# Guard-key block-diagonal build on the Pool engine: full-partition instructions with half-masked per-partition scalars, and the constants that feed them

A Trainium2 kernel in raw Bass for eight cores, reviewed for correctness before it was run.

## The reference

~~~python
import numpy as np
import jax
import jax.numpy as jnp
def _softmax(x, axis=-1):
    return jax.nn.softmax(x, axis=axis)
def _gelu(x):
    return jax.nn.gelu(x, approximate=True)
def _silu(x):
    return jax.nn.silu(x)
def _sigmoid(x):
    return jax.nn.sigmoid(x)
def _layernorm(x, axis=-1, eps=1e-5):
    m = jnp.mean(x, axis=axis, keepdims=True)
    v = jnp.var(x, axis=axis, keepdims=True)
    return (x - m) / jnp.sqrt(v + eps)
def _scatter_add(tgt, idx, src, axis=0):
    return tgt.at[idx].add(src)
def _segment_sum(src, seg, n):
    return jax.ops.segment_sum(src, seg, n)
kernel_name = 'mk_seq_postln_d1_jaxref_1024_7b060e'
def setup_inputs(seed: int = 0):
    np.random.seed(seed)
    _w = jnp.asarray
    def _L0_attn_setup():
        import jax, jax.numpy as jnp
        import numpy as np
        import math
        B, S, E, H = (2, 2048, 1024, 16)
        D = E // H
        WINDOW = 512
        EPS = 1e-05
        def _layernorm(x, gamma, beta):
            mu = jnp.mean(x, axis=-1, keepdims=True)
            var = jnp.var(x, axis=-1, keepdims=True)
            return (x - mu) * jax.lax.rsqrt(var + EPS) * gamma + beta
        key = jax.random.key(seed)
        ks = jax.random.split(key, 5)
        return {'x': jax.random.normal(ks[0], (B, S, E), jnp.float32), 'W_qkv': jax.random.normal(ks[1], (E, 3 * E), jnp.float32) * E ** (-0.5), 'b_qkv': jax.random.normal(ks[2], (3 * E,), jnp.float32) * 0.02, 'q_gamma': jnp.ones((D,), jnp.float32), 'q_beta': jnp.zeros((D,), jnp.float32), 'k_gamma': jnp.ones((D,), jnp.float32), 'k_beta': jnp.zeros((D,), jnp.float32), 'W_out': jax.random.normal(ks[3], (E, E), jnp.float32) * E ** (-0.5), 'b_out': jax.random.normal(ks[4], (E,), jnp.float32) * 0.02}
    _L0_attn_in = _L0_attn_setup()
    def _L0_ffn_setup():
        import jax, jax.numpy as jnp
        import numpy as np
        EPS_RMS = 1e-06
        EPS_ACT = 1e-05
        def simple_rms_norm(x):
            ms = jnp.mean(jnp.square(x), axis=-1, keepdims=True)
            return x * jax.lax.rsqrt(ms + EPS_RMS)
        def activation_quant(x):
            absmax = jnp.max(jnp.abs(jax.lax.stop_gradient(x)), axis=-1, keepdims=True)
            scale = 127.0 / jnp.clip(absmax, EPS_ACT, None)
            q = jnp.clip(jnp.round(x * scale), -128.0, 127.0) / scale
            return x + jax.lax.stop_gradient(q - x)
        key = jax.random.key(seed)
        k1, k2, k3 = jax.random.split(key, 3)
        B, S, D_IN, D_OUT = (8, 8192, 1024, 1024)
        x = jax.random.normal(k1, (B, S, D_IN), dtype=jnp.float32)
        w_int8 = jax.random.randint(k2, (D_OUT, D_IN), -128, 128, dtype=jnp.int32)
        weight_scale = jnp.float32(127.0 / 0.06)
        bias = jax.random.normal(k3, (D_OUT,), dtype=jnp.float32) * 0.01
        return {'x': x, 'w_int8': w_int8, 'weight_scale': weight_scale, 'bias': bias}
    _L0_ffn_in = _L0_ffn_setup()
    _d = {
        "L0_attn_x": _L0_attn_in["x"],
        "L0_attn_W_qkv": _L0_attn_in["W_qkv"],
        "L0_attn_b_qkv": _L0_attn_in["b_qkv"],
        "L0_attn_q_gamma": _L0_attn_in["q_gamma"],
        "L0_attn_q_beta": _L0_attn_in["q_beta"],
        "L0_attn_k_gamma": _L0_attn_in["k_gamma"],
        "L0_attn_k_beta": _L0_attn_in["k_beta"],
        "L0_attn_W_out": _L0_attn_in["W_out"],
        "L0_attn_b_out": _L0_attn_in["b_out"],
        "L0_ffn_w_int8": _L0_ffn_in["w_int8"],
        "L0_ffn_weight_scale": _L0_ffn_in["weight_scale"],
        "L0_ffn_bias": _L0_ffn_in["bias"],
    }
    _x0 = _d["L0_attn_x"]
    _d["L0_attn_x"] = jax.random.normal(jax.random.fold_in(jax.random.key(seed), 1), (8, 2048, 1024), dtype=_x0.dtype)
    del _x0
    return _d
def reference(L0_attn_x, L0_attn_W_qkv, L0_attn_b_qkv, L0_attn_q_gamma, L0_attn_q_beta, L0_attn_k_gamma, L0_attn_k_beta, L0_attn_W_out, L0_attn_b_out, L0_ffn_w_int8, L0_ffn_weight_scale, L0_ffn_bias):
    def _L0_attn_ref(x, W_qkv, b_qkv, q_gamma, q_beta, k_gamma, k_beta, W_out, b_out):
        import jax, jax.numpy as jnp
        import numpy as np
        import math
        B, S, E, H = (2, 2048, 1024, 16)
        D = E // H
        WINDOW = 512
        EPS = 1e-05
        def _layernorm(x, gamma, beta):
            mu = jnp.mean(x, axis=-1, keepdims=True)
            var = jnp.var(x, axis=-1, keepdims=True)
            return (x - mu) * jax.lax.rsqrt(var + EPS) * gamma + beta
        b, s, e = x.shape
        qkv = (x @ W_qkv + b_qkv).reshape(b, s, 3, H, D).transpose(2, 0, 3, 1, 4)
        q, k, v = (qkv[0], qkv[1], qkv[2])
        q = _layernorm(q, q_gamma, q_beta)
        k = _layernorm(k, k_gamma, k_beta)
        scores = jnp.einsum('bhqd,bhkd->bhqk', q, k) / math.sqrt(D)
        row = jnp.arange(s)[:, None]
        col = jnp.arange(s)[None, :]
        masked = (col > row) | (row - col >= WINDOW)
        scores = jnp.where(masked[None, None], -jnp.inf, scores)
        attn = jax.nn.softmax(scores, axis=-1)
        out = jnp.einsum('bhqk,bhkd->bhqd', attn, v)
        out = out.transpose(0, 2, 1, 3).reshape(b, s, e)
        return out @ W_out + b_out
    def _L0_ffn_ref(x, w_int8, weight_scale, bias):
        import jax, jax.numpy as jnp
        import numpy as np
        EPS_RMS = 1e-06
        EPS_ACT = 1e-05
        def simple_rms_norm(x):
            ms = jnp.mean(jnp.square(x), axis=-1, keepdims=True)
            return x * jax.lax.rsqrt(ms + EPS_RMS)
        def activation_quant(x):
            absmax = jnp.max(jnp.abs(jax.lax.stop_gradient(x)), axis=-1, keepdims=True)
            scale = 127.0 / jnp.clip(absmax, EPS_ACT, None)
            q = jnp.clip(jnp.round(x * scale), -128.0, 127.0) / scale
            return x + jax.lax.stop_gradient(q - x)
        w_deq = w_int8.astype(jnp.float32) * (1.0 / weight_scale) * weight_scale ** 0 * weight_scale
        w_deq = w_int8.astype(jnp.float32) * weight_scale
        x_norm = simple_rms_norm(x)
        x_q = activation_quant(x_norm)
        return jnp.einsum('bsd,od->bso', x_q, w_deq) + bias
    x = L0_attn_x
    x = _layernorm(x + _L0_attn_ref(x, L0_attn_W_qkv, L0_attn_b_qkv, L0_attn_q_gamma, L0_attn_q_beta, L0_attn_k_gamma, L0_attn_k_beta, L0_attn_W_out, L0_attn_b_out), axis=-1)
    x = _layernorm(x + _L0_ffn_ref(x, L0_ffn_w_int8, L0_ffn_weight_scale, L0_ffn_bias), axis=-1)
    return x
~~~

## The kernel before

This version failed with a data race:

~~~text
RaceCondition: Serialization hazard (Pool instruction with Q7 core 4 reading SBUF partitions 64-79 then Pool instruction with Q7 core 0 reading SBUF partitions 64-79): the earlier instruction is Pool instruction #18 and engine Pool is only synchronized with Pool instructions through #17 when the current instruction issues; two Q7 cores both reading, or both writing, the same 16 SBUF partitions at the same time can corrupt data and hang the Pool engine (seen on trn2 hardware). Make the Pool engine wait for the earlier instruction's completion before it issues the current one.
Earlier instruction:
I-6560 :  PL TensorTensor out=[dt.bfloat16@sqq_set:[[512, 128], [1, 512]]] in=[dt.bfloat16@zbq_set:[[512, 128], [1, 512]], dt.bfloat16@zbq_set:[[512, 128], [1, 512]]] op=AluOpType.mult  update:S[sq_ready]++1
Current instruction:
I-6564 :  PL TensorScalarPtr out=[dt.bfloat16@bd_set+32832:[[512, 64], [1, 63]]] in=[dt.bfloat16@kT_set+524288:[[8192, 64], [1, 63]], dt.float32@cv_s_set+2050:[[32, 64], [1, 1]], dt.float32@hv_set+514:[[8, 64], [1, 1]]] op0=AluOpType.mult reverse0=False op1=AluOpType.add reverse1=False apply_transpose=False is_tensor_scalar_addr=False is_scalar_tensor_tensor=False is_tensor_tensor_scan=False negate_second_output=False 
~~~

~~~python
import numpy as np
import ml_dtypes
import contextlib
import concourse.bass as bass
import concourse.mybir as mybir
from concourse.bass_utils import run_bass_kernel_spmd
F32 = mybir.dt.float32
BF16 = mybir.dt.bfloat16
I32 = mybir.dt.int32
AF = mybir.ActivationFunctionType
ALU = mybir.AluOpType
AX = mybir.AxisListType
BF16NP = ml_dtypes.bfloat16
S = 2048
E = 1024
H = 16
D = 64
NT = S // 128
NG = NT // 4
NP = NG * 8
ALPHA = 0.5
MAGIC = 12582912.0
NKEY = 63
FIRST, LAST = -4, 42
U_R4 = ([(4, 0, 0, 4)], "diag0")
U_R3 = ([(3, 0, 0, 4)], "far3")
U_R20 = ([(2, 0, 0, 3), (0, 384, 0, 1)], "far23")
U_R57 = ([(5, 0, 1, 3), (7, 384, 3, 1)], "diag03")
U_R16 = ([(1, 0, 0, 2), (6, 256, 2, 2)], "far1diag2")
U_R6 = ([(6, 256, 2, 2)], "diag2")
def units(g):
    return [U_R4, U_R57, U_R6] if g == 0 else [U_R4, U_R3, U_R20, U_R57, U_R16]
def base(p):
    return 3 * p if p < 8 else 24 + 5 * (p - 8)
def pv_units(s, j):
    out = []
    if 0 <= s < NP:
        out += [(s, i) for i in {3: [0, 1], 4: [2]}.get(j, [])]
    if 8 <= s - 1 < NP:
        out += [(s - 1, i) for i in {0: [3], 1: [4]}.get(j, [])]
    return out
def proj_tile(s):
    g, c = s // 8 - 1, s % 8
    return 4 * g + c - 1 if 1 <= c <= 4 and 0 <= g < NG else None
def ffn_tile(s):
    t = proj_tile(s - 4)
    return t
def chunk(s):
    return s + 4 if 0 <= s + 4 < NP else None
def v_unit(s):
    v = s + 4
    return (v // 8, v % 4, v % 8 // 4) if 0 <= v < NP else None
def build_nc():
    nc = bass.Bass("TRN2", target_bir_lowering=False)
    def dram(n, shape, dt_=F32):
        return nc.dram_tensor(n, shape, dt_, kind="ExternalInput").ap()
    d_x = dram("x", [S, E])
    d_xT = dram("xT", [NG, 128, 8, 512])
    d_wqk = dram("wqk", [8, 128, 8, 256])
    d_wv = dram("wv", [128, 8, E])
    d_wo = dram("wo", [128, 8, E])
    d_w8 = dram("w8", [128, 8, E], I32)
    d_cv = dram("cv", [128, 32])
    d_bo = dram("bo", [128, E])
    d_fb = dram("fb", [128, E])
    d_cb = dram("cb", [128, 896], BF16)
    d_pc = dram("pc", [128, 128])
    d_out = nc.dram_tensor("out", [S, E], F32, kind="ExternalOutput").ap()
    st = contextlib.ExitStack()
    with st:
        def sb(n, s, dt_):
            return st.enter_context(nc.sbuf_tensor(n, s, dt_)).ap()
        def ps(n, s, dt_):
            return st.enter_context(nc.psum_tensor(n, s, dt_)).ap()
        def sem(n):
            return st.enter_context(nc.semaphore(n))
        wqk = sb("wqk_s", [128, 8 * 8 * 256], BF16).rearrange("p (c k n) -> p c k n", k=8, n=256)
        wv = sb("wv_s", [128, 8 * E], BF16).rearrange("p (k n) -> p k n", n=E)
        wo = sb("wo_s", [128, 8 * E], BF16).rearrange("p (k n) -> p k n", n=E)
        wf = sb("wf_s", [128, 8 * E], BF16).rearrange("p (k n) -> p k n", n=E)
        xT = [sb("xT%d" % i, [128, 8 * 512], BF16).rearrange("p (k n) -> p k n", n=512)
              for i in range(2)]
        kT = sb("kT", [128, 8 * 1024], BF16).rearrange("p (c n) -> p c n", n=1024)
        qa = [sb("qa%d" % i, [128, 8 * 512], BF16).rearrange("p (c n) -> p c n", n=512)
              for i in range(2)]
        vt = sb("vt", [128, 8 * 8 * 192], BF16).rearrange("p (t c n) -> p t c n", c=8, n=192)
        pT = [sb("pT%d" % i, [128, 1024], BF16) for i in range(4)]
        xh_all = sb("xh", [128, 4 * E], F32)
        xh = [xh_all[:, i * E:(i + 1) * E] for i in range(4)]
        wst = [xh_all[:, i * 2048:(i + 1) * 2048] for i in range(2)]
        q8 = [sb("q8_%d" % i, [128, E], BF16) for i in range(2)]
        q8T = [sb("q8T%d" % i, [128, E], BF16) for i in range(2)]
        zb = [sb("zb%s" % n, [128, 512], BF16) for n in "qk"]
        sq = [sb("sq%s" % n, [128, 512], BF16) for n in "qk"]
        lnv = sb("lnv", [128, 1024], F32)
        nrm = sb("nrm", [128, 512], BF16)
        q8s = sb("q8s", [128, 512], BF16)
        bd = sb("bd", [128, 512], BF16)
        crep = sb("crep", [128, 512], BF16)
        rec = sb("rec", [128, 512], F32)
        qtmp = sb("qtmp", [128, 512], F32)
        bo = sb("bo_s", [128, E], BF16)
        fb = sb("fb_s", [128, E], BF16)
        cb = sb("cb_s", [128, 896], BF16)
        ident, id32, blk, masks = cb[:, 0:128], cb[:, 128:256], cb[:, 256:384], cb[:, 384:896]
        pc = crep.bitcast(F32)[:, 0:128]
        cv = sb("cv_s", [128, 32], F32)
        hv = sb("hv", [128, 8], F32)
        bqk = sb("bqk", [128, 16], F32)
        wmean = [sb("wmean%d" % i, [128, 32], F32) for i in range(2)]
        gmax = sb("gmax", [128, 8], F32)
        stats = [sb("stats%d" % i, [128, 32], F32) for i in range(4)]
        gq8, bq8, kap, eps5, eps6 = [hv[:, i:i + 1] for i in range(5)]
        gk, wsr = cv[:, 2:3], cv[:, 4:5]
        bvr = q8T[0].rearrange("p (k n) -> p k n", n=128)
        sc = [ps("sc%d" % i, [128, 1024], F32) for i in range(2)]
        ov = [ps("ov%d" % i, [128, 512], F32) for i in range(2)]
        d0 = ps("d0", [128, 512], F32)
        d1 = ps("d1", [128, 512], F32)
        d1b = d1.bitcast(BF16)
        s_const = sem("const_in")
        s_wst = [sem("wst_in%d" % i) for i in range(2)]
        s_xT = [sem("xT_in%d" % i) for i in range(2)]
        s_wv, s_wo, s_w8, s_rep = sem("wv_in"), sem("wo_in"), sem("w8_in"), sem("rep_in")
        s_xh = [sem("xh_in%d" % i) for i in range(4)]
        s_o = [sem("out_done%d" % i) for i in range(4)]
        s_bmm = sem("bias_mm")
        s_z = sem("z_done")
        s_var = sem("var_done")
        s_gd = sem("guard_done")
        s_C = sem("shift_done")
        s_V = sem("v_done")
        s_S = sem("scores_done")
        s_pv = sem("pv_done")
        s_proj = sem("proj_done")
        s_q8T = sem("q8T_done")
        s_ffn = sem("ffn_done")
        s_dv = sem("dve_step")
        s_pre = sem("dve_prepared")
        s_cen = sem("w_centred")
        s_nm = sem("zb_read")
        s_q8s = sem("q8s_ready")
        s_kp = sem("keys_ready")
        s_cr = sem("crep_ready")
        s_qp = sem("queries_ready")
        s_vev = sem("v_ready")
        s_at = sem("attn_ready")
        s_h = sem("h_ready")
        s_mv = sem("h_stats")
        s_ms = sem("x1_ms")
        s_q8 = sem("q8_ready")
        s_q8e = sem("q8T_ready")
        s_y = sem("y_ready")
        s_mv2 = sem("y_stats")
        s_out = sem("out_ready")
        s_bo = sem("bo_ready")
        s_ac = sem("act_step")
        s_zb = sem("zb_ready")
        s_lnv = sem("lnvar_ready")
        s_rstd = sem("rstd_ready")
        s_exp = sem("exp_done")
        s_rec = sem("rec_ready")
        s_r1 = sem("h_rstd")
        s_r2 = sem("x1_rms")
        s_r3 = sem("y_rstd")
        s_pl = sem("pool_prepared")
        s_sq = sem("sq_ready")
        s_pm = sem("masked")
        s_bd = sem("bd_ready")
        s_xb = sem("xh_bias")
        s_xf = sem("x1_bias")
        def half(ap, h):
            return ap[:, h * 512:(h + 1) * 512]
        def both(ap, c0, c1):
            return ap.rearrange("p (h n) -> p h n", n=512)[:, :, c0:c1]
        def sync_program(e):
            e.dma_start(out=cv, in_=d_cv).then_inc(s_const, 16)
            e.dma_start(out=cb, in_=d_cb).then_inc(s_const, 16)
            e.dma_start(out=pc, in_=d_pc).then_inc(s_const, 16)
            for c in range(8):
                if c >= 2:
                    e.wait_ge(s_cen, c - 1)
                e.dma_start(out=wst[c % 2].rearrange("p (k n) -> p k n", n=256), in_=d_wqk[c]
                            ).then_inc(s_wst[c % 2], 16)
            for t in range(NT):
                if t < 4:
                    e.wait_ge(s_cen, 8)
                else:
                    e.wait_ge(s_out, t - 3)
                    e.dma_start(out=d_out[(t - 4) * 128:(t - 3) * 128, :], in_=xh[t % 4]
                                ).then_inc(s_o[t % 4], 16)
                    e.wait_ge(s_o[t % 4], 16 * (t // 4))
                e.dma_start(out=xh[t % 4], in_=d_x[t * 128:(t + 1) * 128, :]
                            ).then_inc(s_xh[t % 4], 16)
            for t in range(NT - 4, NT):
                e.wait_ge(s_out, t + 1)
                e.dma_start(out=d_out[t * 128:(t + 1) * 128, :], in_=xh[t % 4]
                            ).then_inc(s_o[t % 4], 16)
            for i in range(4):
                e.wait_ge(s_o[i], 16 * (NT // 4))
        def tensor_program(e):
            free = {}
            def take(bank):
                if bank in free:
                    e.wait_ge(*free[bank])
            def z(n, i):
                g, c = n // 8, n % 8
                take("d0")
                if i == 0:
                    e.wait_ge(s_xT[g % 2], 16 * (g // 2 + 1))
                    if g == 0:
                        e.wait_ge(s_cen, c + 1)
                for k in range(8):
                    m = e.matmul(d0, wqk[:, c, k, i * 128:(i + 1) * 128], xT[g % 2][:, k, :],
                                 start=(k == 0), stop=(k == 7))
                m.then_inc(s_z, 1)
                free["d0"] = (s_zb, 2 * n + i + 1)
            def var(n, i):
                take("d1")
                e.wait_ge(s_sq, 2 * n + i + 1)
                e.matmul(d1, blk, sq[i], start=True, stop=True).then_inc(s_var, 1)
                free["d1"] = (s_lnv, 2 * n + i + 1)
            def guard(n):
                take("d1")
                e.wait_ge(s_q8s, n + 1)
                e.wait_ge(s_bd, n + 1)
                for i in range(4):
                    m = e.matmul(d1[:, i * 128:(i + 1) * 128], q8s[:, i * 128:(i + 1) * 128],
                                 bd[:, i * 128:(i + 1) * 128], start=True, stop=True)
                m.then_inc(s_gd, 1)
                free["d1"] = (s_cr, n + 1)
            def shift(n):
                take("d1")
                for i in range(4):
                    m = e.matmul(d1[:, i * 128:(i + 1) * 128], crep[:, i * 128:(i + 1) * 128],
                                 id32, start=True, stop=True)
                m.then_inc(s_C, 1)
                free["d1"] = (s_qp, n + 1)
            def v(s):
                g, i, hf = v_unit(s)
                take("d0")
                if s == FIRST:
                    e.wait_ge(s_wv, 16)
                for k in range(8):
                    m = e.matmul(d0, xT[g % 2][:, k, i * 128:(i + 1) * 128], half(wv[:, k], hf),
                                 start=(k == 0), stop=(k == 7))
                m.then_inc(s_V, 1)
                free["d0"] = (s_vev, s + 5)
            def proj(t, hf):
                g, i = t // 4, t % 4
                take("d0")
                e.wait_ge(s_at, 8 * g + 8)
                for k in range(8):
                    m = e.matmul(d0, qa[g % 2][:, k, i * 128:(i + 1) * 128], half(wo[:, k], hf),
                                 start=(k == 0), stop=(k == 7))
                m.then_inc(s_proj, 1)
                free["d0"] = (s_h, 2 * t + hf + 1)
            def ffn(t, hf):
                take("d0")
                e.wait_ge(s_q8e, t + 1)
                if t == 0:
                    e.wait_ge(s_w8, 16)
                for k in range(8):
                    m = e.matmul(d0, q8T[t % 2][:, k * 128:(k + 1) * 128], half(wf[:, k], hf),
                                 start=(k == 0), stop=(k == 7))
                m.then_inc(s_ffn, 1)
                free["d0"] = (s_y, 2 * t + hf + 1)
            def q8_transposes(t):
                take("d1")
                e.wait_ge(s_q8, t + 1)
                for k in range(8):
                    m = e.transpose(d1b[:, k * 128:(k + 1) * 128],
                                    q8[t % 2][:, k * 128:(k + 1) * 128], ident)
                m.then_inc(s_q8T, 1)
                free["d1"] = (s_q8e, t + 1)
            def scores(p, u):
                g, c = p // 8, p % 8
                k = base(p) + u
                if u == 0:
                    e.wait_ge(s_qp, p + 1)
                if k >= 2:
                    e.wait_ge(s_exp, k - 1)
                for r, col, q0, nq in units(g)[u][0]:
                    slot = (4 * g - 4 + r) % 8
                    for h in range(2):
                        m = e.matmul(sc[k % 2][:, h * 512 + col:h * 512 + col + nq * 128],
                                     kT[64 * h:64 * h + 64, c, slot * 128:(slot + 1) * 128],
                                     qa[g % 2][64 * h:64 * h + 64, c, q0 * 128:(q0 + nq) * 128],
                                     start=True, stop=True)
                m.then_inc(s_S, 1)
            def pv(p, u):
                g, c = p // 8, p % 8
                k = base(p) + u
                if u == 0:
                    if p:
                        e.wait_ge(s_at, p)
                    e.wait_ge(s_vev, 8 * g + 4 * (c // 4) + 4)
                e.wait_ge(s_pm, k + 1)
                pieces = units(g)[u][0]
                last_u = len(units(g)) - 1
                for i, (r, col, q0, nq) in enumerate(pieces):
                    slot = (4 * g - 4 + r) % 8
                    for h in range(2):
                        m = e.matmul(ov[h][:, q0 * 128:(q0 + nq) * 128],
                                     vt[:, slot, c, 64 * h:64 * h + 128],
                                     pT[k % 4][:, h * 512 + col:h * 512 + col + nq * 128],
                                     start=(u == 0), stop=(u == last_u and i == len(pieces) - 1))
                m.then_inc(s_pv, 1)
            e.wait_ge(s_const, 48)
            e.matmul(d0[:, 0:16], pc, cv[:, 8:24], start=True, stop=True).then_inc(s_bmm, 1)
            free["d0"] = (s_pre, 2)
            for s in range(FIRST, LAST):
                n, vs = chunk(s), v_unit(s)
                tp, tf = proj_tile(s), ffn_tile(s)
                tq = proj_tile(s - 3)
                for j in range(5):
                    if 0 <= s < NP and j < len(units(s // 8)):
                        scores(s, j)
                    if n is not None and j < 2:
                        z(n, j)
                    if vs is not None and j == 2:
                        v(s)
                    if j >= 3 and tp is not None:
                        proj(tp, j - 3)
                    if j >= 3 and tf is not None:
                        ffn(tf, j - 3)
                    for p, u in pv_units(s, j):
                        pv(p, u)
                    if j == 0 and tq is not None:
                        q8_transposes(tq)
                    if n is not None and 1 <= j <= 2:
                        var(n, j - 1)
                    if j == 3 and chunk(s - 1) is not None:
                        guard(n - 1 if n is not None else NP - 1)
                    if j == 4 and chunk(s - 1) is not None:
                        e.wait_ge(s_cr, chunk(s - 1) + 1)
                        shift(chunk(s - 1))
                    if s == 4 and j >= 3:
                        take("d0")
                        e.wait_ge(s_wo, 16)
                        for k in range(8):
                            m = e.matmul(d0, bvr[:, k, :], half(wo[:, k], j - 3),
                                         start=(k == 0), stop=(k == 7))
                        m.then_inc(s_bmm, 1)
                        free["d0"] = (s_bo, j - 2)
        def vector_program(e):
            step = [0]
            def mark(i):
                step[0] += 1
                i.then_inc(s_dv, 1)
            def centre(c):
                w = wst[c % 2].rearrange("p (s u) -> p s u", u=64)
                wm = wmean[c % 2]
                e.wait_ge(s_wst[c % 2], 16 * (c // 2 + 1))
                mark(e.tensor_reduce(out=wm, in_=w, axis=AX.X, op=ALU.add))
                e.wait_ge(s_dv, step[0])
                mark(e.tensor_single_scalar(out=wm, in_=wm, scalar=1.0 / 64, op=ALU.mult))
                e.wait_ge(s_dv, step[0])
                e.tensor_tensor(
                    out=wqk[:, c].rearrange("p k (s u) -> p (k s) u", u=64), in0=w,
                    in1=wm.rearrange("p (s u) -> p s u", u=1).broadcast_to([128, 32, 64]),
                    op=ALU.subtract).then_inc(s_cen, 1)
            def normalise(n):
                g, c = n // 8, n % 8
                e.wait_ge(s_rstd, n + 1)
                mark(e.tensor_mul(nrm, zb[0], half(lnv, 0)))
                e.wait_ge(s_dv, step[0])
                if n:
                    e.wait_ge(s_gd, n)
                e.tensor_scalar(out=q8s, in0=nrm, scalar1=gq8, scalar2=bq8,
                                op0=ALU.mult, op1=ALU.add).then_inc(s_q8s, 1)
                e.wait_ge(s_q8s, n + 1)
                if g >= 2:
                    e.wait_ge(s_proj, 8 * (g - 1))
                mark(e.tensor_scalar(out=qa[g % 2][:, c, :], in0=q8s, scalar1=gk, scalar2=None,
                                     op0=ALU.mult))
                e.tensor_mul(nrm, zb[1], half(lnv, 1)).then_inc(s_nm, 1)
                e.wait_ge(s_nm, n + 1)
                if n >= 16:
                    e.wait_ge(s_S, base(n - 7))
                slot = (4 * g) % 8
                e.tensor_scalar(out=kT[:, c, slot * 128:(slot + 4) * 128], in0=nrm,
                                scalar1=ALPHA, scalar2=None, op0=ALU.add).then_inc(s_kp, 1)
            def guard_max(n):
                dv = d1.rearrange("p (s u) -> p s u", u=64)
                e.wait_ge(s_gd, n + 1)
                if n == 0:
                    mark(e.tensor_reduce(out=gmax[:, 0:2], in_=dv[:, 0:2, 0:1], axis=AX.X,
                                         op=ALU.max, negate=True))
                    mark(e.tensor_reduce(out=gmax[:, 2:8], in_=dv[:, 2:8, 0:NKEY], axis=AX.X,
                                         op=ALU.max, negate=True))
                else:
                    mark(e.tensor_reduce(out=gmax, in_=dv[:, :, 0:NKEY], axis=AX.X, op=ALU.max,
                                         negate=True))
                e.wait_ge(s_dv, step[0])
                if n:
                    e.wait_ge(s_C, n)
                else:
                    e.wait_ge(s_pre, 2)
                e.tensor_tensor(
                    out=crep.rearrange("p (s u) -> p s u", u=64),
                    in0=dv[:, :, 63:64].broadcast_to([128, 8, 64]),
                    in1=gmax.rearrange("p (s u) -> p s u", u=1).broadcast_to([128, 8, 64]),
                    op=ALU.add).then_inc(s_cr, 1)
            def shift_queries(n):
                q = qa[n // 8 % 2][:, n % 8, :]
                e.wait_ge(s_C, n + 1)
                e.tensor_add(q, d1, q).then_inc(s_qp, 1)
            def v_evict(s):
                g, i, hf = v_unit(s)
                e.wait_ge(s_V, s + 5)
                dst = vt[:, (4 * g + i) % 8, 4 * hf:4 * hf + 4, :].rearrange(
                    "p c (s u) -> p c s u", u=64)
                for h in range(2):
                    m = e.tensor_copy(
                        out=dst[:, :, 2 * h, :],
                        in_=d0.rearrange("p (c s u) -> p c s u", s=2, u=64)[:, :, h, :])
                    if h == 0:
                        mark(m)
                    else:
                        m.then_inc(s_vev, 1)
            def attn_out(p):
                g, c = p // 8, p % 8
                e.wait_ge(s_rec, p + 1)
                for h in range(2):
                    r = slice(64 * h, 64 * h + 64)
                    m = e.tensor_mul(qa[g % 2][r, c, :], ov[h][r, :], rec[r, :])
                    if h == 0:
                        mark(m)
                    else:
                        m.then_inc(s_at, 1)
            def h_evict(t, hf):
                L = stats[t % 4]
                e.wait_ge(s_proj, 2 * t + hf + 1)
                if hf == 0:
                    e.wait_ge(s_xb, t + 1)
                h = half(xh[t % 4], hf)
                e.tensor_add(h, d0, h).then_inc(s_h, 1)
                e.wait_ge(s_h, 2 * t + hf + 1)
                mark(e.bn_stats(out=L[:, 6 * hf:6 * hf + 6], in_=h))
                if hf == 1:
                    e.wait_ge(s_dv, step[0])
                    e.bn_aggr(out=L[:, 12:14], in_=L[:, 0:12]).then_inc(s_mv, 1)
            def first_norm(t):
                L, x1 = stats[t % 4], xh[t % 4]
                e.wait_ge(s_r1, t + 1)
                e.tensor_scalar(out=L[:, 15:16], in0=L[:, 13:14], scalar1=L[:, 14:15],
                                scalar2=L[:, 14:15], op0=ALU.mult, op1=ALU.mult
                                ).then_inc(s_ms, 1)
                mark(e.tensor_scalar(out=x1, in0=x1, scalar1=L[:, 12:13], scalar2=L[:, 14:15],
                                     op0=ALU.subtract, op1=ALU.mult))
                e.wait_ge(s_dv, step[0])
                mark(e.tensor_reduce(out=L[:, 17:18], in_=x1, axis=AX.X, op=ALU.max,
                                     apply_absolute_value=True))
            def quant_scales(t):
                L = stats[t % 4]
                e.wait_ge(s_r2, t + 1)
                e.wait_ge(s_dv, step[0])
                mark(e.tensor_scalar(out=L[:, 18:19], in0=L[:, 17:18], scalar1=L[:, 16:17],
                                     scalar2=1e-5, op0=ALU.mult, op1=ALU.max))
                e.wait_ge(s_dv, step[0])
                mark(e.reciprocal(out=L[:, 19:20], in_=L[:, 18:19]))
                mark(e.tensor_scalar(out=L[:, 21:22], in0=L[:, 18:19], scalar1=wsr,
                                     scalar2=1.0 / 127, op0=ALU.mult, op1=ALU.mult))
                e.wait_ge(s_dv, step[0] - 1)
                mark(e.tensor_scalar(out=L[:, 20:21], in0=L[:, 19:20], scalar1=L[:, 16:17],
                                     scalar2=127.0, op0=ALU.mult, op1=ALU.mult))
            def quantise(t):
                L, x1 = stats[t % 4], xh[t % 4]
                e.wait_ge(s_dv, step[0])
                if t >= 2:
                    e.wait_ge(s_q8T, t - 1)
                for hf in range(2):
                    mark(e.tensor_scalar(out=qtmp, in0=half(x1, hf), scalar1=L[:, 20:21],
                                         scalar2=MAGIC, op0=ALU.mult, op1=ALU.add))
                    e.wait_ge(s_dv, step[0])
                    m = e.tensor_scalar(out=half(q8[t % 2], hf), in0=qtmp, scalar1=MAGIC,
                                        scalar2=None, op0=ALU.subtract)
                    if hf == 0:
                        mark(m)
                    else:
                        m.then_inc(s_q8, 1)
            def q8T_evict(t):
                e.wait_ge(s_q8T, t + 1)
                if t >= 2:
                    e.wait_ge(s_ffn, 2 * (t - 1))
                e.tensor_copy(out=q8T[t % 2], in_=d1b).then_inc(s_q8e, 1)
            def y_evict(t, hf):
                L = stats[t % 4]
                e.wait_ge(s_ffn, 2 * t + hf + 1)
                if hf == 0:
                    e.wait_ge(s_xf, t + 1)
                y = half(xh[t % 4], hf)
                e.scalar_tensor_tensor(out=y, in0=d0, scalar=L[:, 21:22], in1=y,
                                       op0=ALU.mult, op1=ALU.add).then_inc(s_y, 1)
                e.wait_ge(s_y, 2 * t + hf + 1)
                mark(e.bn_stats(out=L[:, 6 * hf:6 * hf + 6], in_=y))
                if hf == 1:
                    e.wait_ge(s_dv, step[0])
                    e.bn_aggr(out=L[:, 12:14], in_=L[:, 0:12]).then_inc(s_mv2, 1)
            def second_norm(t):
                L, y = stats[t % 4], xh[t % 4]
                e.wait_ge(s_r3, t + 1)
                e.tensor_scalar(out=y, in0=y, scalar1=L[:, 12:13], scalar2=L[:, 14:15],
                                op0=ALU.subtract, op1=ALU.mult).then_inc(s_out, 1)
            mark(e.memset(eps5, 1e-5))
            mark(e.memset(eps6, 1e-6))
            e.wait_ge(s_const, 48)
            mark(e.tensor_scalar(out=hv[:, 0:2], in0=cv[:, 0:2], scalar1=0.125, scalar2=None,
                                 op0=ALU.mult))
            e.scalar_tensor_tensor(out=kap, in0=gk, scalar=-ALPHA, in1=cv[:, 3:4],
                                   op0=ALU.mult, op1=ALU.add).then_inc(s_pre, 1)
            e.wait_ge(s_bmm, 1)
            e.tensor_copy(out=bqk, in_=d0[:, 0:16]).then_inc(s_pre, 1)
            centre(0)
            centre(1)
            for s in range(FIRST, LAST):
                n = chunk(s)
                m1, m2 = chunk(s - 1), chunk(s - 2)
                tp, tf = proj_tile(s), ffn_tile(s)
                tb, tq, to = proj_tile(s - 1), proj_tile(s - 3), ffn_tile(s - 1)
                if m2 is not None:
                    shift_queries(m2)
                if m1 is not None:
                    normalise(m1)
                if tq is not None:
                    q8T_evict(tq)
                if s + 6 < 8:
                    centre(s + 6)
                if tb is not None:
                    first_norm(tb)
                if to is not None:
                    second_norm(to)
                if v_unit(s) is not None:
                    v_evict(s)
                if 0 <= s - 1 < NP:
                    attn_out(s - 1)
                if tb is not None:
                    quant_scales(tb)
                for hf in range(2):
                    if tp is not None:
                        h_evict(tp, hf)
                    if tf is not None:
                        y_evict(tf, hf)
                    if s == 4:
                        if hf == 0:
                            e.wait_ge(s_rep, 32)
                        e.wait_ge(s_bmm, 2 + hf)
                        e.tensor_add(half(bo, hf), d0, half(bo, hf)).then_inc(s_bo, 1)
                    if hf == 0 and m1 is not None:
                        guard_max(m1)
                if tb is not None:
                    quantise(tb)
                if s == -1:
                    e.tensor_copy(out=bvr, in_=cv[:, 24:32].rearrange("p (k u) -> p k u", u=1)
                                  .broadcast_to([128, 8, 128])).then_inc(s_pre, 1)
        def scalar_program(e):
            step = [0]
            def mark(i):
                step[0] += 1
                i.then_inc(s_ac, 1)
            def z_evict(n, i):
                e.wait_ge(s_z, 2 * n + i + 1)
                if n:
                    e.wait_ge(s_nm, n)
                else:
                    e.wait_ge(s_pre, 2)
                col = 8 * i + n % 8
                e.activation(out=zb[i], in_=d0, func=AF.Identity, bias=bqk[:, col:col + 1]
                             ).then_inc(s_zb, 1)
            def ln_var(n, i):
                e.wait_ge(s_var, 2 * n + i + 1)
                e.activation(out=half(lnv, i), in_=d1, func=AF.Ln, bias=eps5).then_inc(s_lnv, 1)
            def exp_unit(p, u):
                k = base(p) + u
                e.wait_ge(s_S, k + 1)
                if k >= 4:
                    e.wait_ge(s_pv, k - 3)
                if units(p // 8)[u] is U_R6:
                    e.activation(out=both(pT[k % 4], 256, 512), in_=both(sc[k % 2], 256, 512),
                                 func=AF.Exp).then_inc(s_exp, 1)
                else:
                    e.activation(out=pT[k % 4], in_=sc[k % 2], func=AF.Exp).then_inc(s_exp, 1)
            def denominators(p):
                e.wait_ge(s_pv, base(p + 1))
                if p:
                    e.wait_ge(s_at, p)
                mark(e.activation(out=rec[0:64, :], in_=ov[0][64:128, :], func=AF.Ln))
                mark(e.activation(out=rec[64:128, :], in_=ov[1][0:64, :], func=AF.Ln))
                e.wait_ge(s_ac, step[0])
                e.activation(out=rec, in_=rec, func=AF.Exp, scale=-1.0).then_inc(s_rec, 1)
            def rstd(L, c_in, c_out, eps, ready):
                mark(e.activation(out=L[:, 22:23], in_=L[:, c_in:c_in + 1], func=AF.Ln, bias=eps))
                e.wait_ge(s_ac, step[0])
                e.activation(out=L[:, c_out:c_out + 1], in_=L[:, 22:23], func=AF.Exp, scale=-0.5
                             ).then_inc(ready, 1)
            for s in range(FIRST, LAST):
                n = chunk(s)
                tb, to = proj_tile(s - 1), ffn_tile(s - 1)
                for j in range(5):
                    if 0 <= s < NP and j < len(units(s // 8)):
                        exp_unit(s, j)
                    if j == 0 and tb is not None:
                        e.wait_ge(s_mv, tb + 1)
                        rstd(stats[tb % 4], 13, 14, eps5, s_r1)
                    if j == 0 and to is not None:
                        e.wait_ge(s_mv2, to + 1)
                        rstd(stats[to % 4], 13, 14, eps5, s_r3)
                    if n is not None and j < 2:
                        z_evict(n, j)
                    if j == 2 and 0 <= s - 1 < NP:
                        denominators(s - 1)
                    if j == 2 and tb is not None:
                        e.wait_ge(s_ms, tb + 1)
                        rstd(stats[tb % 4], 15, 16, eps6, s_r2)
                    if n is not None and 2 <= j <= 3:
                        ln_var(n, j - 2)
                    if n is not None and j == 3:
                        e.wait_ge(s_lnv, 2 * n + 2)
                        e.activation(out=lnv, in_=lnv, func=AF.Exp, scale=-0.5
                                     ).then_inc(s_rstd, 1)
        def gpsimd_program(e):
            def square(n, i):
                e.wait_ge(s_zb, 2 * n + i + 1)
                if n:
                    e.wait_ge(s_var, 2 * n + i - 1)
                e.tensor_mul(sq[i], zb[i], zb[i]).then_inc(s_sq, 1)
            def mask(p, u):
                k = base(p) + u
                t = pT[k % 4]
                how = units(p // 8)[u][1]
                far, diag = masks[:, 0:128], masks[:, 256:384]
                e.wait_ge(s_exp, k + 1)
                def on(c0, c1, m):
                    w = c1 - c0
                    mb = m.rearrange("p (h n) -> p h n", h=1).broadcast_to([128, 2, w])
                    return e.tensor_mul(both(t, c0, c1), both(t, c0, c1), mb)
                if how == "diag0":
                    m = on(0, 128, diag)
                elif how == "far3":
                    m = on(384, 512, far)
                elif how == "far23":
                    m = on(256, 512, masks[:, 0:256])
                elif how == "far1diag2":
                    m = on(128, 384, masks[:, 128:384])
                elif how == "diag2":
                    m = on(256, 384, diag)
                else:
                    on(0, 128, diag)
                    m = on(384, 512, diag)
                m.then_inc(s_pm, 1)
            def guard_keys(n):
                g, c = n // 8, n % 8
                e.wait_ge(s_kp, n + 1)
                if n:
                    e.wait_ge(s_gd, n)
                for h in range(2):
                    r = slice(64 * h, 64 * h + 64)
                    dst = bd.rearrange("p (i n) -> p i n", n=128)[r, :, 64 * h:64 * h + NKEY]
                    src = kT[r, c, :].rearrange("p (i n) -> p i n", n=128)
                    at = [((4 * g + i - 1) % 8 if g or i else 0) for i in range(4)]
                    for i0, i1 in [(0, 1), (1, 4)]:
                        m = e.tensor_scalar(out=dst[:, i0:i1, :],
                                            in0=src[:, at[i0]:at[i0] + i1 - i0, 0:NKEY],
                                            scalar1=gk[r, :], scalar2=kap[r, :],
                                            op0=ALU.mult, op1=ALU.add)
                m.then_inc(s_bd, 1)
            def add_bias(t, row, ready):
                e.tensor_add(xh[t % 4], xh[t % 4], row).then_inc(ready, 1)
            e.dma_start(out=xT[0], in_=d_xT[0]).then_inc(s_xT[0], 16)
            e.dma_start(out=wv, in_=d_wv).then_inc(s_wv, 16)
            e.dma_start(out=xT[1], in_=d_xT[1]).then_inc(s_xT[1], 16)
            e.dma_start(out=bo, in_=d_bo).then_inc(s_rep, 16)
            e.dma_start(out=fb, in_=d_fb).then_inc(s_rep, 16)
            e.dma_start(out=wo, in_=d_wo).then_inc(s_wo, 16)
            e.dma_start(out=wf, in_=d_w8).then_inc(s_w8, 16)
            e.memset(vt[:, :, :, 64:128], 1.0)
            e.memset(bd, 0.0).then_inc(s_pl, 1)
            e.wait_ge(s_pre, 1)
            e.wait_ge(s_pl, 1)
            for h in range(2):
                r = slice(64 * h, 64 * h + 64)
                col = bd.rearrange("p (i n) -> p i n", n=128)[r, :, 64 * h + 63:64 * h + 64]
                e.tensor_copy(out=col, in_=kap[r, :].rearrange("p (i u) -> p i u", u=1)
                              .broadcast_to([64, 4, 1])).then_inc(s_pl, 1)
            e.wait_ge(s_pl, 3)
            for s in range(FIRST, LAST):
                n, m1 = chunk(s), chunk(s - 1)
                tx, tg = proj_tile(s + 1), proj_tile(s - 2)
                if s >= 4 and s % 8 == 4 and s // 8 + 2 < NG:
                    g = s // 8 + 2
                    e.wait_ge(s_V, 8 * (g - 2) + 8)
                    e.wait_ge(s_z, 16 * (g - 2) + 16)
                    e.dma_start(out=xT[g % 2], in_=d_xT[g]).then_inc(s_xT[g % 2], 16)
                for j in range(5):
                    if n is not None and 1 <= j <= 2:
                        square(n, j - 1)
                    if 0 <= s < NP and j < len(units(s // 8)):
                        mask(s, j)
                    if j == 1 and m1 is not None:
                        guard_keys(m1)
                    if j == 3 and tx is not None:
                        if tx == 0:
                            e.wait_ge(s_bo, 2)
                        e.wait_ge(s_xh[tx % 4], 16 * (tx // 4 + 1))
                        add_bias(tx, bo, s_xb)
                    if j == 3 and tg is not None:
                        if tg == 0:
                            e.wait_ge(s_rep, 32)
                        e.wait_ge(s_q8, tg + 1)
                        add_bias(tg, fb, s_xf)
        with nc.Block() as block:
            @block.sync
            def _(e):
                sync_program(e)
            @block.tensor
            def _(e):
                tensor_program(e)
            @block.vector
            def _(e):
                vector_program(e)
            @block.scalar
            def _(e):
                scalar_program(e)
            @block.gpsimd
            def _(e):
                gpsimd_program(e)
    return nc
def constants():
    i = np.arange(128)
    far = (i[:, None] > i[None, :]).astype(np.float32)
    diag = (i[:, None] <= i[None, :]).astype(np.float32)
    eye = np.eye(128, dtype=np.float32)
    blk = (i[:, None] // 64 == i[None, :] // 64).astype(np.float32) / 64
    cb = np.concatenate([eye, eye / 32, blk, far, far, diag, diag], axis=1).astype(BF16NP)
    return cb, eye - blk
def kernel(L0_attn_x, L0_attn_W_qkv, L0_attn_b_qkv, L0_attn_q_gamma,
           L0_attn_q_beta, L0_attn_k_gamma, L0_attn_k_beta, L0_attn_W_out,
           L0_attn_b_out, L0_ffn_w_int8, L0_ffn_weight_scale, L0_ffn_bias):
    nc = build_nc()
    x = np.ascontiguousarray(np.asarray(L0_attn_x, dtype=np.float32))
    w = np.asarray(L0_attn_W_qkv, np.float32)
    b = np.asarray(L0_attn_b_qkv, np.float32)
    cb, pc = constants()
    cv = np.zeros((128, 32), np.float32)
    for i, a in enumerate([L0_attn_q_gamma, L0_attn_q_beta, L0_attn_k_gamma, L0_attn_k_beta]):
        cv[:, i] = np.tile(np.asarray(a, np.float32), 2)
    cv[:, 4] = np.asarray(L0_ffn_weight_scale, np.float32).reshape(())
    cv[:, 8:24] = b[:2 * E].reshape(16, 128).T
    cv[:, 24:32] = b[2 * E:].reshape(8, 128).T
    def by_partition(a):
        return np.ascontiguousarray(a.reshape(8, 128, E).transpose(1, 0, 2))
    com = {
        "wqk": np.ascontiguousarray(
            w[:, :2 * E].reshape(8, 128, 2, 8, 128).transpose(3, 1, 0, 2, 4)
        ).reshape(8, 128, 8, 256),
        "wv": by_partition(np.ascontiguousarray(w[:, 2 * E:])),
        "wo": by_partition(np.asarray(L0_attn_W_out, np.float32)),
        "w8": by_partition(np.ascontiguousarray(np.asarray(L0_ffn_w_int8, np.int32).T)),
        "cv": cv,
        "bo": np.tile(np.asarray(L0_attn_b_out, np.float32), (128, 1)),
        "fb": np.tile(np.asarray(L0_ffn_bias, np.float32), (128, 1)),
        "cb": cb,
        "pc": pc,
    }
    in_maps = [dict(com, x=np.ascontiguousarray(x[i]), xT=np.ascontiguousarray(
        x[i].reshape(NG, 512, 8, 128).transpose(0, 3, 2, 1))) for i in range(8)]
    res = run_bass_kernel_spmd(nc, in_maps, core_ids=list(range(8)))
    return np.stack([np.asarray(r["out"], dtype=np.float32)
                     for r in res.results], axis=0)
~~~

## The change

The previous version built the block-diagonal key matrix `bd` with Pool instructions on 64 partitions at a time. The second half then gave Q7 core 0 partitions that core 4 could still be using. This version runs every Pool instruction on all 128 partitions. Two indicator columns of `cv` produce `gkh[h]` and `kaph[h]`, which are zero outside head half `h`, so one `tensor_scalar` writes both the key values and the off-diagonal zeros, and the memset of `bd` is dropped.

~~~diff
--- before.py
+++ after.py
@@ -104,15 +104,16 @@
         cb = sb("cb_s", [128, 896], BF16)
         ident, id32, blk, masks = cb[:, 0:128], cb[:, 128:256], cb[:, 256:384], cb[:, 384:896]
         pc = crep.bitcast(F32)[:, 0:128]
         cv = sb("cv_s", [128, 32], F32)
-        hv = sb("hv", [128, 8], F32)
+        hv = sb("hv", [128, 12], F32)
         bqk = sb("bqk", [128, 16], F32)
         wmean = [sb("wmean%d" % i, [128, 32], F32) for i in range(2)]
         gmax = sb("gmax", [128, 8], F32)
         stats = [sb("stats%d" % i, [128, 32], F32) for i in range(4)]
         gq8, bq8, kap, eps5, eps6 = [hv[:, i:i + 1] for i in range(5)]
         gk, wsr = cv[:, 2:3], cv[:, 4:5]
+        gkh, kaph = [hv[:, 6 + h:7 + h] for h in range(2)], [hv[:, 8 + h:9 + h] for h in range(2)]
         bvr = q8T[0].rearrange("p (k n) -> p k n", n=128)
         sc = [ps("sc%d" % i, [128, 1024], F32) for i in range(2)]
         ov = [ps("ov%d" % i, [128, 512], F32) for i in range(2)]
         d0 = ps("d0", [128, 512], F32)
@@ -507,10 +508,15 @@
             mark(e.memset(eps6, 1e-6))
             e.wait_ge(s_const, 48)
             mark(e.tensor_scalar(out=hv[:, 0:2], in0=cv[:, 0:2], scalar1=0.125, scalar2=None,
                                  op0=ALU.mult))
-            e.scalar_tensor_tensor(out=kap, in0=gk, scalar=-ALPHA, in1=cv[:, 3:4],
-                                   op0=ALU.mult, op1=ALU.add).then_inc(s_pre, 1)
+            mark(e.scalar_tensor_tensor(out=kap, in0=gk, scalar=-ALPHA, in1=cv[:, 3:4],
+                                        op0=ALU.mult, op1=ALU.add))
+            e.wait_ge(s_dv, step[0])
+            mark(e.tensor_scalar(out=hv[:, 6:8], in0=cv[:, 5:7], scalar1=gk, scalar2=None,
+                                 op0=ALU.mult))
+            e.tensor_scalar(out=hv[:, 8:10], in0=cv[:, 5:7], scalar1=kap, scalar2=None,
+                            op0=ALU.mult).then_inc(s_pre, 1)
             e.wait_ge(s_bmm, 1)
             e.tensor_copy(out=bqk, in_=d0[:, 0:16]).then_inc(s_pre, 1)
             centre(0)
             centre(1)
@@ -653,17 +659,16 @@
                 g, c = n // 8, n % 8
                 e.wait_ge(s_kp, n + 1)
                 if n:
                     e.wait_ge(s_gd, n)
+                src = kT[:, c, :].rearrange("p (i n) -> p i n", n=128)
+                at = [((4 * g + i - 1) % 8 if g or i else 0) for i in range(4)]
                 for h in range(2):
-                    r = slice(64 * h, 64 * h + 64)
-                    dst = bd.rearrange("p (i n) -> p i n", n=128)[r, :, 64 * h:64 * h + NKEY]
-                    src = kT[r, c, :].rearrange("p (i n) -> p i n", n=128)
-                    at = [((4 * g + i - 1) % 8 if g or i else 0) for i in range(4)]
+                    dst = bd.rearrange("p (i n) -> p i n", n=128)[:, :, 64 * h:64 * h + NKEY]
                     for i0, i1 in [(0, 1), (1, 4)]:
                         m = e.tensor_scalar(out=dst[:, i0:i1, :],
                                             in0=src[:, at[i0]:at[i0] + i1 - i0, 0:NKEY],
-                                            scalar1=gk[r, :], scalar2=kap[r, :],
+                                            scalar1=gkh[h], scalar2=kaph[h],
                                             op0=ALU.mult, op1=ALU.add)
                 m.then_inc(s_bd, 1)
             def add_bias(t, row, ready):
                 e.tensor_add(xh[t % 4], xh[t % 4], row).then_inc(ready, 1)
@@ -674,17 +679,15 @@
             e.dma_start(out=fb, in_=d_fb).then_inc(s_rep, 16)
             e.dma_start(out=wo, in_=d_wo).then_inc(s_wo, 16)
             e.dma_start(out=wf, in_=d_w8).then_inc(s_w8, 16)
             e.memset(vt[:, :, :, 64:128], 1.0)
-            e.memset(bd, 0.0).then_inc(s_pl, 1)
             e.wait_ge(s_pre, 1)
+            for h in range(2):
+                col = bd.rearrange("p (i n) -> p i n", n=128)[:, :, 64 * h + 63:64 * h + 64]
+                m = e.tensor_copy(out=col, in_=kaph[h].rearrange("p (i u) -> p i u", u=1)
+                                  .broadcast_to([128, 4, 1]))
+            m.then_inc(s_pl, 1)
             e.wait_ge(s_pl, 1)
-            for h in range(2):
-                r = slice(64 * h, 64 * h + 64)
-                col = bd.rearrange("p (i n) -> p i n", n=128)[r, :, 64 * h + 63:64 * h + 64]
-                e.tensor_copy(out=col, in_=kap[r, :].rearrange("p (i u) -> p i u", u=1)
-                              .broadcast_to([64, 4, 1])).then_inc(s_pl, 1)
-            e.wait_ge(s_pl, 3)
             for s in range(FIRST, LAST):
                 n, m1 = chunk(s), chunk(s - 1)
                 tx, tg = proj_tile(s + 1), proj_tile(s - 2)
                 if s >= 4 and s % 8 == 4 and s // 8 + 2 < NG:
@@ -744,8 +747,9 @@
     cb, pc = constants()
     cv = np.zeros((128, 32), np.float32)
     for i, a in enumerate([L0_attn_q_gamma, L0_attn_q_beta, L0_attn_k_gamma, L0_attn_k_beta]):
         cv[:, i] = np.tile(np.asarray(a, np.float32), 2)
+    cv[:64, 5], cv[64:, 6] = 1.0, 1.0
     cv[:, 4] = np.asarray(L0_ffn_weight_scale, np.float32).reshape(())
     cv[:, 8:24] = b[:2 * E].reshape(16, 128).T
     cv[:, 24:32] = b[2 * E:].reshape(8, 128).T
     def by_partition(a):
~~~

## The check

The check is the build for the chip, then a run in the instruction-level simulator with its race detector on. The run must end, and the outputs must be finite and agree with the reference within bounds. The ways it can end:

A. it passes
B. a data race: two accesses to the same memory (SBUF, PSUM or DRAM) that nothing orders, a PSUM bank conflict among them
C. a semaphore race: a wait that different increments can meet, or an increment or clear that is not ordered with a wait and can change what the wait sees
D. deadlock or hang: instructions wait on each other for ever, whether the build finds the cycle, the simulator stops, or the run times out
E. NaN or inf turns up in an output or on the way
F. wrong values: finite, but they differ from the reference by more than the check allows
G. a read of memory that was never written or still holds another tile's data, or an access out of bounds
H. the build refuses the kernel: no space, an operand or instruction that the hardware rules do not allow, or a check of the builder such as low-precision accumulation
I. the chip stops the program with an error

## The review, before the run

**Pool partition ownership.** After the change, every Pool compute operand starts at partition 0 and spans 128 partitions: `square`, `mask`, `guard_keys`, `add_bias`, the `vt` memset and the two column copies. Core k therefore always touches partitions 16k to 16k+15, as the Trainium skill's GPSIMD page describes, so the reported hazard cannot recur. No `r = slice(64 * h, ...)` remains in `gpsimd_program`.

**Coverage of `bd` without the memset.** `bd` has 512 columns, as four blocks of 128. For h = 0 and 1, `guard_keys` writes columns 64h to 64h+62 of all four blocks, `(0,1)` then `(1,4)`. Setup writes columns 63 and 127. Every column is written on all partitions before `s_bd` lets `guard` read.

**Zeros by multiplication.** The other half is now `kT*0 + 0`, which needs finite `kT`.
- `normalise` writes all 128 partitions of four slots before `s_kp`.
- Group 0 reads slots 0 and 0..2. Group 1 reads 3 and 4..6, group 2 reads 7 and 0..2, group 3 reads 3 and 4..6.
- All are written for the same `c`, so no NaN enters.

**`hv` constants.**
- Columns 6..9 are free, since `gq8` to `eps6` use 0..4. `cv` columns 5 and 6 were unused.
- `kap` is the fourth mark and `e.wait_ge(s_dv, step[0])` waits for 4 before `kap` is read as a scalar.
- `hv[:, 8:10]` carries `s_pre` itself, which Pool waits on.
- `hv[:, 6:8]` is only marked, but `centre(0)` waits on `s_dv`, long before the `s_kp` that Pool needs.

**Counts.** `s_pre` still reaches 1 at the constants and 2 at `bqk`, so `free["d0"] = (s_pre, 2)` holds. `s_pl` now has one increment and one wait for 1. The column copies and `guard_keys` write disjoint columns.

**`bd` and `kT` reuse.** `guard_keys(n)` waits for `s_gd >= n`. `normalise(n)` also waits for `s_gd >= n`, so Pool's earlier `kT` reads are over. PE's reads are covered by `s_S >= base(n-7)`, for example 29 at n = 16, which is pairs 0..8.

**Code beyond the old stop.** The old run ended at an early `guard_keys` call, so the later stages were traced too.
- `pT`: exp of unit k waits for pv k-4. At s = 8, unit 4 (k = 28) needs pv 24 = (8,0), issued at j = 3 after scores(8,3). No cycle.
- `ov`: pv(s,0) needs `attn_out(s-1)`, hence `denominators(s-1)`, hence pv(s-1,4) at j = 1. No cycle.
- `vt`: `v_evict(12)` overwrites slot 0 with no direct pv wait, but `v(12)` at j = 2 follows pv(11,3) and pv(11,4) in PE order.
- `d0` and `d1`: each `take` waits on the previous evictor, and evictors run in the same order on ACT and DVE.
- `qa`: n = 16 waits for `s_proj >= 8`; projection tile 3 is at s = 12, `normalise(16)` at s = 13.
- `xh`: second_norm(0) is at s = 14 and add_bias(4) at s = 16. The final output count is 64 per `s_o`.
- Same-engine DVE reads after writes all have an `s_dv` or named wait.

**Space.** The tensors sum to about 211,728 bytes per partition against about 208 KiB. The change adds 16 bytes. PSUM uses exactly eight banks.

**Numerics.** The diagonal half computes the same `gk*kT + kap`. The shift cancels: kT holds nrm + 0.5, queries gain C/32, and 64·0.5/32 = 1. `guard_max` restricts the first tile to one key only for n = 0, not for all of group 0. With unit gamma and zero beta, scores lie within ±8, so exp neither overflows nor vanishes. Quantised integers are exact in bf16, and 1024·127·128 is below 2^24. Rounding flips from bf16 attention cost around one percent.

**Least trusted.** The attention and FFN stages after the first guard did not run in the version that stopped, notably pv's `stop` being set only on the last piece, and the final tolerance.

Chances: A 77%, B 7%, C 2%, D 3%, E 2%, F 5%, G 1%, H 2%, I 1%.
Forecast: A.

## The result

The version failed with a data race.

~~~text
RaceCondition: Single-core race (core 0)
WRITE(qtmp) without proper synchronization with prior op READ(qtmp) which is DVE instruction #215, but this WRITE is only synchronized with DVE instructions through #214.
Prior Instruction I-4161 : DVE TensorScalarPtr out=[dt.bfloat16@q8_0_set:[[1024, 128], [1, 512]]] in=[dt.float32@qtmp_set:[[512, 128], [1, 512]], 12582912] op0=AluOpType.subtract reverse0=False op1=AluOpType.bypass reverse1=False apply_transpose=False is_tensor_scalar_addr=False is_scalar_tensor_tensor=False is_tensor_tensor_scan=False negate_second_output=False  update:S[dve_step]++1
Current Instruction I-4162 : DVE TensorScalarPtr out=[dt.float32@qtmp_set:[[512, 128], [1, 512]]] in=[dt.float32@xh_set+512:[[4096, 128], [1, 512]], dt.float32@stats0_set+20:[[32, 128], [1, 1]], 12582912] op0=AluOpType.mult reverse0=False op1=AluOpType.add reverse1=False apply_transpose=False is_tensor_scalar_addr=False is_scalar_tensor_tensor=False is_tensor_tensor_scan=False negate_second_output=False  update:S[dve_step]++1
~~~

## The repair

A later version passed the same check. Against the failing version:

~~~diff
--- before.py
+++ after.py
@@ -469,9 +469,12 @@
             def quantise(t):
                 L, x1 = stats[t % 4], xh[t % 4]
                 e.wait_ge(s_dv, step[0])
+                if t:
+                    e.wait_ge(s_q8, t)
                 if t >= 2:
                     e.wait_ge(s_q8T, t - 1)
                 for hf in range(2):
+                    e.wait_ge(s_dv, step[0])
                     mark(e.tensor_scalar(out=qtmp, in0=half(x1, hf), scalar1=L[:, 20:21],
                                          scalar2=MAGIC, op0=ALU.mult, op1=ALU.add))
                     e.wait_ge(s_dv, step[0])
~~~

## Which parts matter

Each of these was run through the same check:

- only the part of the repair at lines 472 to 472 (from `if t >= 2:`) of the failing version: failed with a data race, as before
- only the part of the repair at lines 475 to 475 (from `mark(e.tensor_scalar(out=qtmp, in0=half(x1, hf), scalar1=L[:, 20:21],`) of the failing version: passed the check

## Why

**The fault.** It lies in `quantise`, which the change did not touch. The scratch tile `qtmp` is a single buffer, and both trips of `for hf in range(2)` use it:

- `mark(e.tensor_scalar(out=qtmp, in0=half(x1, hf), ...))` writes it.
- `e.wait_ge(s_dv, step[0])` waits for that write.
- `m = e.tensor_scalar(out=half(q8[t % 2], hf), in0=qtmp, ...)` reads it.

In trip `hf == 0` the read is marked on `s_dv`, but nothing waits for that mark before trip `hf == 1` writes `qtmp` again. The only wait in the loop sits between the write and the read. It orders the read after the write. It does not order the next write after the read.

**How the message follows.** The prior instruction is the `hf == 0` subtract: it reads `qtmp`, writes `q8_0` and updates `dve_step`. The current instruction is the `hf == 1` multiply: its input is `xh_set+512`, the second half of `xh[0]`, and its scalar is `stats0_set+20`, which is `L[:, 20:21]`. The subtract is DVE instruction #215, so the multiply before it is #214. The last wait on the engine is the one after that multiply, which is why the detector reports order "through #214". The operands give t as a multiple of 4. Tile 0 contains the same pair and comes first on the engine, so it is the natural reading.

**Why it appeared now.** The old stop was in `guard_keys`. Its operands (`kT_set+524288` with one block of 63 keys, output `bd_set+32832`) are half h = 1, block 0, slot 0, c = 0. Block 0 reads slot 0 only in group 0, so this was n = 0, at s = -3. The first `quantise` runs when `proj_tile(s - 1)` is 0, at s = 10. The old run ended before reaching it. The Pool change did its job, and the run went on to a fault that was already there.

**The repair.** The second insertion, `e.wait_ge(s_dv, step[0])` at the top of the `hf` loop, removes the fault.

- In trip `hf == 1`, `step[0]` already counts the `hf == 0` subtract, so the multiply waits for that read to complete.
- In trip `hf == 0` the wait repeats the one at the head of `quantise`, with no mark between them, and adds nothing.

The run of this part alone passed the check. It is a cure and does not merely silence the detector, because the engine really waits for the reader before the rewrite.

The first insertion, `if t: e.wait_ge(s_q8, t)`, orders the previous tile's `hf == 1` subtract before this tile's first write. Alone it failed with a data race as before. It is not needed for the check either: between two tiles DVE issues later marked instructions in `first_norm` and `quant_scales` and waits for them on `s_dv`. Those waits already place the earlier subtract before the new write.

The passing run also supports the changed Pool code, the `hv` constants and the removed `bd` memset, since the repair leaves all of them as they were.

**Not settled.** The evidence does not show whether the unordered write would have given wrong values. The detector stopped the run before any outputs were compared.

## On a chip

Nothing shown settles whether a chip would be harmed. The Trainium skill's VectorE page reports measured stale data for a same-engine read after an unwaited write and warns that the pipeline drain is no visibility fence, but it gives no measurement for a write that follows an unwaited read, which is the case here. What is certain from the code is only that no semaphore orders the two.

## The review in hindsight

The review forecast A and gave B 7 percent. The step that went wrong is "Same-engine DVE reads after writes all have an `s_dv` or named wait." That sentence tests one direction only. The opposite one, a rewrite after a read on the same engine, was not tested, and `qtmp` is not mentioned anywhere in the review.

The code showed the gap. `qtmp` is one tile used twice per call, and the only wait inside the loop falls between write and read. `normalise` offers the contrast in the same file: within one call, the second write of `nrm` comes after `e.wait_ge(s_q8s, n + 1)`, which waits for its reader. Asking of `qtmp` "which wait covers its last reader before the second write?" has no answer in the loop.

The review was right that the Pool hazard could not recur and that the new constants and counts hold, since the repair leaves them unchanged and the check passed. It was also right to look beyond the old stop. It named the attention and FFN stages as least trusted, but pointed there at `stop` and the tolerance instead of at scratch reuse.

## What to carry to other kernels

When one scratch tile is written, read and written again on a single engine, check both directions: the read must wait for the write, and the next write must wait for the last read. A wait that sits only between write and read leaves the second trip of a loop uncovered. When a change clears an early stop, check the same-engine reuse of every buffer in the code that had never run, because the next failure can lie far from the edit.
